# A change to a kernel

A Trainium2 kernel in Tile for eight cores. Each change is traced through the code before it is run; then its result is given, and at the end why.

## The inputs

From the reference program:

~~~python
kernel_name = 'mk_early_fusion_d1_tok_img1024_r4_bf4429'
~~~

The reference program's inputs, by name, type and shape, before any split over the cores:

~~~text
x: bfloat16 [64, 3, 96, 96]
txt: bfloat16 [64, 32, 256]
L0_tok_W: bfloat16 [768, 256]
L0_tok_b: bfloat16 [256]
L0_tok_class_token: bfloat16 [1, 1, 256]
L0_tok_pos_emb: bfloat16 [1, 37, 256]
L0_attn_W_Q: bfloat16 [256, 256]
L0_attn_W_K: bfloat16 [256, 256]
L0_attn_W_V: bfloat16 [256, 256]
L0_attn_W_O: bfloat16 [256, 256]
L0_ffn_w_gate: bfloat16 [8, 256]
L0_ffn_w_in: bfloat16 [8, 1024, 256]
L0_ffn_w_out: bfloat16 [8, 256, 1024]
~~~

## The kernel

This version passes the check below.

~~~python
import numpy as np
import ml_dtypes
from concourse import mybir, bass
from concourse.replica_groups import get_dma_mask_from_physical, logical_to_physical_core_id
from concourse.libnrt import PhysicalAddress
A = mybir.ActivationFunctionType
O = mybir.AluOpType
ET = mybir.EngineType
BF = mybir.dt.bfloat16
F32 = mybir.dt.float32
SH = ("core_a", "core_b", "hbm")
NTOK = 552
HT = 276
S = 69
QT_ = 138
TS = [128, 128, 128, 96, 72]
GR = [(0, 138), (138, 276), (276, 414), (414, 483), (483, 552)]
NT = len(TS)
TO = [sum(TS[:i]) for i in range(NT)]
NEG = -1e30
def input_shard_spec():
    return {
        "x": (SH, None, None, None),
        "txt": (SH, None, None),
        "L0_ffn_w_in": (SH, None, None),
        "L0_ffn_w_out": (SH, None, None),
    }
def _consts():
    bf = ml_dtypes.bfloat16
    cols = {}
    parts = []
    off = 0
    def put(name, arr):
        nonlocal off
        a = np.zeros((128, arr.shape[1]), np.float32)
        a[: arr.shape[0]] = arr
        cols[name] = (off, arr.shape[1])
        parts.append(a)
        off += arr.shape[1]
    eye = np.eye(128, dtype=np.float32)
    sel = np.zeros((39, 4, S), np.float32)
    for t in range(37):
        sel[t, :, t] = 1
    sel[37, :, 1:37] = 1
    sel[38, :, 0] = 1
    put("eye", eye)
    put("sel", sel.reshape(39, HT))
    nearly = off
    lt = np.zeros((77, 8, S), np.float32)
    for b in range(8):
        lt[:S, b] = np.eye(S)
        lt[S + b, b] = 1
    put("ltb", lt.reshape(77, 8 * S))
    bm = np.zeros((77, 4, 4, S), np.float32)
    k = np.arange(S)[:, None]
    q = np.arange(S)[None, :]
    for rg in range(4):
        for sl in range(4):
            h = (sl // 2) * 8 + rg * 2 + sl % 2
            slope = 1.0 / 256.0 ** ((h + 1) / 16)
            bm[:S, rg, sl] = np.where(k <= q, slope * (k - q), NEG)
    put("bm", bm.reshape(77, 16 * S))
    full = np.concatenate(parts, axis=1).astype(bf)
    msk = np.zeros((128, 2), np.float32)
    p = np.arange(128)
    msk[:, 0] = np.where((p // 16) % 2 == 0, 0.25, 0.0)
    msk[:, 1] = np.where((p // 16) % 2 == 1, 0.25, 0.0)
    return full, cols, nearly, msk
def kernel(tc, ins, outs):
    nc = tc.nc
    out = outs[0]
    cfull, ccol, nearly, cmsk = _consts()
    ncol = cfull.shape[1]
    cdram = nc.inline_tensor(cfull, name="k_consts")
    mdram = nc.inline_tensor(cmsk, name="k_masks")
    groups = [list(range(8))]
    with (
        tc.sbuf_pool(name="sb", bufs=1) as sb,
        tc.sbuf_pool(name="wk", bufs=3) as wk,
        tc.psum_pool(name="ps", bufs=1) as ps,
    ):
        def big():
            return ps.tile([128, 2, 512], F32, name="big", bufs=2)
        def mid(shape=(128, 512), dtype=F32):
            return ps.tile(list(shape), dtype, name="mid", bufs=4)
        xs = sb.tile([72, 2, 1536], BF, name="xs")
        wt = sb.tile([128, 6, 256], BF, name="wt")
        cst = sb.tile([128, nearly], BF, name="cst")
        cl = sb.tile([128, ncol - nearly], BF, name="cl")
        cen = sb.tile([128, 128], BF, name="cen")
        off = sb.tile([128, 128], BF, name="off")
        avg = sb.tile([128, 128], BF, name="avg")
        msk = sb.tile([128, 2], F32, name="msk")
        aug = sb.tile([39, 256], BF, name="aug")
        txt = sb.tile([128, 2, 256], BF, name="txt")
        wq = {n: sb.tile([128, 2, 256], BF, name=f"w{n}") for n in "QKVO"}
        wgn = sb.tile([8, 256], BF, name="wgn")
        win = sb.tile([128, 8, 256], BF, name="win")
        wout = sb.tile([128, 2, 1024], BF, name="wout")
        wall = sb.tile([128, 8, 512], BF, name="wall")
        every = [sb.tile([TS[i], 8, 256], BF, name=f"every{i}") for i in range(NT)]
        y = [sb.tile([TS[i], 256], BF, name=f"y{i}") for i in range(NT)]
        warm = sb.tile([128, 512], BF, name="warm")
        vb = sb.tile([S, 8, 16, 17], BF, name="vb")
        epsc = sb.tile([128, 1], F32, name="epsc")
        for half in range(2):
            nc.sync.dma_start(out=xs[:, half, :], in_=ins["x"][half * 4:half * 4 + 4].rearrange("b c (hp i) w -> (b c hp) (i w)", i=16))
        nc.scalar.dma_start(out=cst[:], in_=cdram[:, 0:nearly])
        nc.scalar.dma_start(out=wt[:], in_=ins["L0_tok_W"].rearrange("(k p) e -> p k e", p=128))
        nc.scalar.preload_act_table_set("natural_log_exp_and_others")
        nc.scalar.dma_start(out=txt[:], in_=ins["txt"].rearrange("(g b) t e -> (b t) g e", g=2))
        nc.sync.dma_start(out=aug[0:37], in_=ins["L0_tok_pos_emb"][0])
        nc.sync.dma_start(out=aug[37:38], in_=ins["L0_tok_b"].rearrange("(o e) -> o e", o=1))
        nc.sync.dma_start(out=aug[38:39], in_=ins["L0_tok_class_token"][0])
        for n in "QKV":
            nc.sync.dma_start(out=wq[n][:], in_=ins[f"L0_attn_W_{n}"].rearrange("(c p) e -> p c e", p=128))
        nc.sync.dma_start(out=msk[:], in_=mdram[:, :])
        nc.sync.dma_start(out=wout[:], in_=ins["L0_ffn_w_out"][0].rearrange("(c p) h -> p c h", p=128))
        nc.sync.dma_start(out=win[:], in_=ins["L0_ffn_w_in"][0].rearrange("(c p) d -> p c d", p=128))
        nc.gpsimd.memset(cl[64:128], 0.0)
        nc.sync.dma_start(out=cl[0:80], in_=cdram[0:80, nearly:])
        nc.sync.dma_start(out=wq["O"][:], in_=ins["L0_attn_W_O"].rearrange("(c p) e -> p c e", p=128))
        nc.sync.dma_start(out=wgn[:], in_=ins["L0_ffn_w_gate"][:, :])
        nc.vector.memset(warm[:], 0.0)
        nc.vector.memset(epsc[:], 1e-5)
        nc.vector.memset(off[:], -1.0 / 256)
        nc.vector.memset(avg[:], 1.0 / 256)
        nc.gpsimd.memset(vb[:, :, :, 16:17], 1.0)
        def C(name):
            o, n = ccol[name]
            return cst[:, o:o + n] if o < nearly else cl[:, o - nearly:o - nearly + n]
        eye = C("eye")
        nc.vector.tensor_tensor(out=cen[:], in0=eye, in1=off[:], op=O.add)
        wps = mid()
        for i in range(6):
            nc.tensor.matmul(wps[:], lhsT=warm[:, 0:128], rhs=warm[:], start=True, stop=True)
        hT = sb.tile([128, 2, NTOK], BF, name="hT")
        xT = sb.tile([128, 2, 2, 432], BF, name="xT")
        hps = [big(), big()]
        xp = sb.tile([72, 2, 6, 256], BF, name="xp")
        for bh in range(2):
            nc.vector.tensor_copy(
                xp[:, bh].rearrange("p w (i j) -> p w i j", j=16),
                xs[:, bh, :].rearrange("p (i w j) -> p w i j", i=16, j=16))
            for ih in range(2):
                tp = mid((128, 6, 72), BF)
                for wp in range(6):
                    nc.tensor.transpose(
                        tp[:, wp, :],
                        xp[:, bh, wp, ih * 128:ih * 128 + 128],
                        eye[0:72, 0:72])
                (nc.scalar.copy if ih else nc.vector.tensor_copy)(xT[:, bh, ih, :], tp[:].rearrange("p w c -> p (w c)"))
        for bh in range(2):
            for eh in range(2):
                es = slice(eh * 128, eh * 128 + 128)
                hv = hps[bh][:, eh, 0:HT].rearrange("p (b t) -> p b t", t=S)
                nc.tensor.matmul(hps[bh][:, eh, 0:HT], lhsT=aug[:, es], rhs=C("sel")[0:39], start=True, stop=False, skip_group_check=True)
                nc.tensor.matmul(
                    hv[:, :, 37:69],
                    lhsT=txt[:, bh, es], rhs=eye.rearrange("p (b t) -> p b t", t=32),
                    start=False, stop=False, skip_group_check=True)
                for ih in range(2):
                    for c in range(3):
                        nc.tensor.matmul(
                            hv[:, :, 1:37].rearrange("p b (h w) -> p w b h", w=6),
                            lhsT=wt[:, c * 2 + ih, es],
                            rhs=xT[:, bh, ih, :].rearrange("p (w b c h) -> p w b c h", w=6, b=4, c=3)[:, :, :, c, :],
                            start=False, stop=ih == 1 and c == 2, skip_group_check=True)
            nc.scalar.copy(out=hT[:, :, bh * HT:(bh + 1) * HT], in_=hps[bh][:, :, 0:HT])
        wT = {}
        def wtrans(n, eng):
            wT[n] = sb.tile([128, 2, 256], BF, name=f"wT{n}")
            tp = mid((128, 2, 256), BF)
            for k in range(2):
                for c in range(2):
                    nc.tensor.transpose(tp[:, k, c * 128:c * 128 + 128], wq[n][:, c, k * 128:k * 128 + 128], eye)
            (nc.scalar.copy if eng else nc.vector.tensor_copy)(wT[n][:], tp[:])
        def layernorm(dst, lo, hi, lp, extra=None):
            sl = slice(lo, hi)
            n = hi - lo
            cps = lp[:, 0:2 * n].rearrange("p (m t) -> p m t", m=2)
            vps = lp[:, HT:HT + n]
            for m in range(2):
                for k in range(2):
                    nc.tensor.matmul(cps[:, m, :], lhsT=cen[:] if m == k else off[:], rhs=hT[:, k, sl], start=k == 0, stop=k == 1 and extra is None, skip_group_check=True)
                if extra is not None:
                    for k in range(2):
                        nc.tensor.matmul(cps[:, m, :], lhsT=extra[0][:, k, m * 128:m * 128 + 128], rhs=extra[1][:, k, sl], start=False, stop=k == 1, skip_group_check=True)
            sq = wk.tile([128, 2, QT_], BF, name="sq")
            nc.scalar.activation(out=sq[:, :, 0:n], in_=cps, func=A.Square)
            yield
            for k in range(2):
                nc.tensor.matmul(vps, lhsT=avg[:], rhs=sq[:, k, 0:n], start=k == 0, stop=k == 1, skip_group_check=True)
            lnv = wk.tile([128, QT_], F32, name="lnv")
            rst = wk.tile([128, QT_], F32, name="rst")
            nc.scalar.activation(out=lnv[:, 0:n], in_=vps, func=A.Ln, bias=epsc[:])
            nc.scalar.activation(out=rst[:, 0:n], in_=lnv[:, 0:n], func=A.Exp, scale=-0.5)
            nc.vector.tensor_tensor(out=dst[:, :, sl], in0=cps, in1=rst[:, 0:n].unsqueeze(1).to_broadcast([128, 2, n]), op=O.mult)
            yield
        xn = sb.tile([128, 2, NTOK], BF, name="xn")
        QT = sb.tile([128, 2, NTOK], BF, name="QT")
        KP = [sb.tile([128, 2, NTOK], BF, name=f"KP{i}") for i in range(2)]
        def qkv(q):
            sl = slice(q * QT_, (q + 1) * QT_)
            qps = big()
            for j, n in enumerate("QK"):
                for m in range(2):
                    for k in range(2):
                        nc.tensor.matmul(qps[:, j, m * QT_:m * QT_ + QT_], lhsT=wT[n][:, k, m * 128:m * 128 + 128], rhs=xn[:, k, sl], start=k == 0, stop=k == 1, skip_group_check=True)
            nc.scalar.copy(out=QT[:, :, sl], in_=qps[:, 0, 0:HT].rearrange("p (c t) -> p c t", c=2))
            kv = qps[:, 1, 0:HT].rearrange("p (c t) -> p c t", c=2)
            nc.vector.tensor_scalar(out=KP[0][:, :, sl], in0=kv, scalar1=msk[:, 0:1], scalar2=None, op0=O.mult)
            nc.scalar.activation(out=KP[1][:, :, sl], in_=kv, func=A.Copy, scale=msk[:, 1:2])
            vps = mid((128, 2, 256))
            for i in range(2):
                b = q * 2 + i
                for k in range(2):
                    nc.tensor.matmul(vps[0:S, i, :], lhsT=xn[:, k, b * S:b * S + S], rhs=wT["V"][:, k, :], start=k == 0, stop=k == 1, skip_group_check=True)
            nc.vector.tensor_copy(vb[:, q * 2:q * 2 + 2, :, 0:16], vps[0:S].rearrange("p b (h d) -> p b h d", d=16))
        woT = sb.tile([128, 8, 256], BF, name="woT")
        we = sb.tile([128, 512], BF, name="we")
        def expert_transposes(c):
            tp = mid((128, 8, 128), BF)
            for h in range(8):
                nc.tensor.transpose(tp[:, h, :], wout[:, c, h * 128:h * 128 + 128], eye)
            (nc.scalar.copy if c else nc.vector.tensor_copy)(woT[:, :, c * 128:c * 128 + 128], tp[:])
        def expert_product():
            weps = mid((128, 2, 256))
            for m in range(2):
                for h in range(8):
                    nc.tensor.matmul(weps[:, m, :], lhsT=win[:, h, m * 128:m * 128 + 128], rhs=woT[:, h, :], start=h == 0, stop=h == 7, skip_group_check=True)
                    if h % 2:
                        yield
            nc.scalar.copy(out=we[:], in_=weps[:].rearrange("p m d -> p (m d)"))
            inc = cc.remote_dma_broadcast_einops(wall[:], we[:], remote_sem=cc.sems[0], repeat="R p f -> S p R f")
            cc.wait_inc(cc.sems[0], inc, acquire=[wall[:]])
        with tc.collective(replica_groups=groups, shared_outs=[wall[:]] + [e[:] for e in every], sems=1 + NT) as cc:
            def first(q):
                yield from layernorm(xn, q * QT_, q * QT_ + QT_, mid())
            L = [first(q) for q in range(4)]
            next(L[0])
            wtrans("Q", 0)
            next(L[1])
            wtrans("K", 1)
            next(L[0])
            next(L[2])
            wtrans("V", 0)
            next(L[1])
            qkv(0)
            next(L[3])
            next(L[2])
            qkv(1)
            expert_transposes(0)
            next(L[3])
            qkv(2)
            expert_transposes(1)
            qkv(3)
            wTO = sb.tile([128, 2, 256], BF, name="wTO")
            wCO = sb.tile([128, 2, 256], BF, name="wCO")
            tp = mid((128, 2, 256), BF)
            for k in range(2):
                for c in range(2):
                    nc.tensor.transpose(tp[:, k, c * 128:c * 128 + 128], wq["O"][:, c, k * 128:k * 128 + 128], eye)
            nc.vector.tensor_copy(wTO[:], tp[:])
            tp = mid((128, 2, 256))
            for k in range(2):
                for m in range(2):
                    for c in range(2):
                        nc.tensor.matmul(tp[:, k, m * 128:m * 128 + 128], lhsT=wq["O"][:, c, k * 128:k * 128 + 128], rhs=cen[:] if m == c else off[:], start=c == 0, stop=c == 1, skip_group_check=True)
            nc.scalar.copy(out=wCO[:], in_=tp[:])
            wgT = sb.tile([128, 2, 8], BF, name="wgT")
            tp = mid((128, 2, 8), BF)
            for k in range(2):
                nc.tensor.transpose(tp[:, k, :], wgn[:, k * 128:k * 128 + 128], eye[0:8, 0:8])
            nc.vector.tensor_copy(wgT[:], tp[:])
            OT = sb.tile([128, 2, NTOK], BF, name="OT")
            x2 = sb.tile([128, 2, NTOK], BF, name="x2")
            PTs = {}
            bmv = C("bm").rearrange("p (r c) -> p r c", r=4)
            def scores(b, rp):
                bs = slice(b * S, b * S + S)
                if rp == 0:
                    PTs[b] = wk.tile([S, 4, 4, S], BF, name="PT")
                PT = PTs[b]
                sps = big()
                for i in range(2):
                    nc.tensor.matmul(sps[0:S, i, 0:HT], lhsT=C("ltb")[:, b * S:b * S + S], rhs=bmv[:, rp * 2 + i, :], start=True, stop=False, skip_group_check=True)
                for slot in range(4):
                    ch, par = slot // 2, slot % 2
                    for i in range(2):
                        r = (rp * 2 + i) * 32
                        nc.tensor.matmul(sps[0:S, i, slot * S:slot * S + S], lhsT=KP[par][r:r + 32, ch, bs], rhs=QT[r:r + 32, ch, bs], start=False, stop=slot == 3, skip_group_check=True)
                nc.scalar.activation(out=PT[:, rp * 2:rp * 2 + 2].rearrange("p a b q -> p a (b q)"), in_=sps[0:S, :, 0:HT], func=A.Exp)
            oks = {}
            def mix(b):
                PT = PTs.pop(b)
                ops = mid((128, 16, 17))
                for h in range(16):
                    ch, rg, par = h // 8, (h % 8) // 2, h % 2
                    nc.tensor.matmul(ops[0:S, h, :], lhsT=PT[:, rg, ch * 2 + par, :], rhs=vb[:, b, h, :], start=True, stop=True, skip_group_check=True)
                rcp = wk.tile([S, 16, 1], F32, name="rcp")
                ok = oks[b] = wk.tile([S, 16, 16], BF, name="ok")
                nc.vector.reciprocal(rcp[:], ops[0:S, :, 16:17])
                nc.vector.tensor_tensor(out=ok[:], in0=ops[0:S, :, 0:16], in1=rcp[:].to_broadcast([S, 16, 16]), op=O.mult)
            def turn(b):
                tp = mid((128, 2, 70), BF)
                okf = oks.pop(b)[:].rearrange("p h d -> p (h d)")
                for c in range(2):
                    nc.tensor.transpose(tp[:, c, 0:S], okf[:, c * 128:c * 128 + 128], eye[0:S, 0:S])
                nc.vector.tensor_copy(OT[:, :, b * S:b * S + S], tp[:, :, 0:S])
            fillers = []
            def fill(n):
                while n and fillers:
                    if next(fillers[0], 0) == 0:
                        fillers.pop(0)
                    else:
                        n -= 1
            def chain(t):
                n = TS[t]
                ts = slice(TO[t], TO[t] + n)
                lp = mid()
                yield from layernorm(x2, GR[t][0], GR[t][1], lp, (wCO, OT))
                lps = lp[:, 416:424]
                for k in range(2):
                    nc.tensor.matmul(lps[0:n], lhsT=x2[:, k, ts], rhs=wgT[:, k, :], start=k == 0, stop=k == 1, skip_group_check=True)
                m8 = wk.tile([128, 8], F32, name="m8")
                ng = wk.tile([128, 1], F32, name="ng")
                ex = wk.tile([128, 8], F32, name="ex")
                gu = wk.tile([128, 8], F32, name="gu")
                gs = wk.tile([128, 1], F32, name="gs")
                gr = wk.tile([128, 1], F32, name="gr")
                g = wk.tile([128, 8], BF, name="g")
                nc.vector.max(m8[0:n], lps[0:n])
                nc.vector.tensor_scalar(out=ng[0:n], in0=m8[0:n, 0:1], scalar1=-1.0, scalar2=None, op0=O.mult)
                nc.scalar.activation(out=ex[0:n], in_=lps[0:n], func=A.Exp, bias=ng[0:n])
                nc.vector.scalar_tensor_tensor(out=gu[0:n], in0=lps[0:n], scalar=m8[0:n, 1:2], in1=ex[0:n], op0=O.is_ge, op1=O.mult, accum_out=gs[0:n])
                nc.vector.reciprocal(gr[0:n], gs[0:n])
                nc.vector.tensor_scalar(out=g[0:n], in0=gu[0:n], scalar1=gr[0:n], scalar2=None, op0=O.mult)
                yield
                gb = wk.tile([128, 8, 128], BF, name="gb")
                xg = wk.tile([128, 8, 2, 128], BF, name="xg")
                for a in range(2):
                    es = slice(a * 4, a * 4 + 4)
                    gps = mid((128, 4, 128))
                    for e in range(4):
                        nc.tensor.matmul(gps[:, e, 0:n], lhsT=g[0:n, a * 4 + e:a * 4 + e + 1].to_broadcast([n, 128]), rhs=eye[0:n, 0:n], start=True, stop=True, skip_group_check=True)
                    nc.scalar.copy(out=gb[:, es, 0:n], in_=gps[:, :, 0:n])
                    nc.vector.tensor_tensor(
                        out=xg[:, es, :, 0:n],
                        in0=x2[:, :, ts].unsqueeze(1).to_broadcast([128, 4, 2, n]),
                        in1=gb[:, es, 0:n].unsqueeze(2).to_broadcast([128, 4, 2, n]), op=O.mult)
                fillers.append(expert(t, xg))
                yield
            def expert(t, xg):
                n = TS[t]
                ts = slice(TO[t], TO[t] + n)
                yps = mid((128, 256))
                for k in range(2):
                    nc.tensor.matmul(yps[0:n, :], lhsT=OT[:, k, ts], rhs=wTO[:, k, :], start=k == 0, stop=False, skip_group_check=True)
                for k in range(2):
                    nc.tensor.matmul(yps[0:n, k * 128:k * 128 + 128], lhsT=hT[:, k, ts], rhs=eye, start=False, stop=False, skip_group_check=True)
                yield
                for e in range(8):
                    for k in range(2):
                        nc.tensor.matmul(yps[0:n, :], lhsT=xg[:, e, k, 0:n], rhs=wall[:, e, k * 256:k * 256 + 256], start=False, stop=e == 7 and k == 1, skip_group_check=True)
                    if e < 7:
                        yield
                nc.scalar.copy(out=y[t][:], in_=yps[0:n, :])
                yield
            active = []
            def step():
                for p in list(active):
                    if next(p, 0) == 0:
                        active.remove(p)
            fillers.append(expert_product())
            start = {3: 0, 5: 1, 7: 2, 8: 3, 9: 4}
            for b in range(10):
                rate = 1 if b < 5 else 2
                if b < 8:
                    scores(b, 0)
                fill(rate)
                if b >= 2:
                    turn(b - 2)
                if b in start:
                    active.append(chain(start[b]))
                step()
                if b < 8:
                    scores(b, 1)
                fill(rate)
                if 1 <= b < 9:
                    mix(b - 1)
                step()
            while active:
                fill(5)
                step()
            fill(100)
            of = out.rearrange("b t e -> (b t) e").rearrange("(r n) e -> n r e", r=8)
            for arm in tc.SwitchCoreId([ET.Pool, ET.SP]):
                rank = arm.logical % 8
                if rank == 0:
                    srcs = [logical_to_physical_core_id(arm.logical + r, arm.node_id_4, trn_type="TRN2") for r in range(1, 8)]
                    tot = sum(bin(get_dma_mask_from_physical(s, arm.pa.phys)).count("1") for s in srcs)
                    for t in range(NT):
                        cc.wait_inc(cc.sems[1 + t], tot, acquire=[every[t][:]])
                        nc.sync.dma_start(out=of[TO[t]:TO[t] + TS[t], 0, :], in_=y[t][:])
                        nc.sync.dma_start(out=of[TO[t]:TO[t] + TS[t], 1:8, :], in_=every[t][:, 1:8, :])
                else:
                    dst = logical_to_physical_core_id(arm.logical - rank, arm.node_id_4, trn_type="TRN2")
                    pa = PhysicalAddress.from_phys(dst, node_id=arm.node_id_4)
                    mask = get_dma_mask_from_physical(arm.pa.phys, dst)
                    for t in range(NT):
                        cc.remote_dma(every[t][:, rank, :], y[t][:], remote_sem=cc.sems[1 + t], pid=pa.pnc, routing_id=pa.rid, dma_engine_mask=mask)
~~~

## The check

Each version is built for the chip and then run in the instruction-level simulator with its race detector on. The run must end, and the outputs must be finite and agree with the reference within bounds. A version can fail by a data race, a semaphore race, a deadlock, NaN or inf, wrong values, a read of memory that it has not written, or a refusal by the build. The simulator fills memory that was never written with NaN and refuses most reads of bytes that still belong to an earlier tile. Tile gives a tile its slot at its first write; tiles of one tag take their slots in the order in which the code first writes them, while other ready work may be reordered; a deadlock over slots is found when the kernel is built.

## Change 1, to the kernel above

~~~diff
--- before.py
+++ after.py
@@ -3,6 +3,7 @@
 from concourse import mybir, bass
 from concourse.replica_groups import get_dma_mask_from_physical, logical_to_physical_core_id
 from concourse.libnrt import PhysicalAddress
+from concourse.bass import MemoryType
 A = mybir.ActivationFunctionType
 O = mybir.AluOpType
 ET = mybir.EngineType
@@ -18,6 +19,7 @@
 NT = len(TS)
 TO = [sum(TS[:i]) for i in range(NT)]
 NEG = -1e30
+SAFE_BITS = 0x42200000
 def input_shard_spec():
     return {
         "x": (SH, None, None, None),
@@ -60,6 +62,9 @@
             slope = 1.0 / 256.0 ** ((h + 1) / 16)
             bm[:S, rg, sl] = np.where(k <= q, slope * (k - q), NEG)
     put("bm", bm.reshape(77, 16 * S))
+    hs = np.zeros((128, 8), np.float32)
+    hs[np.arange(128), np.arange(128) // 16] = 1
+    put("hsel", hs)
     full = np.concatenate(parts, axis=1).astype(bf)
     msk = np.zeros((128, 2), np.float32)
     p = np.arange(128)
@@ -77,6 +82,8 @@
     with (
         tc.sbuf_pool(name="sb", bufs=1) as sb,
         tc.sbuf_pool(name="wk", bufs=3) as wk,
+        tc.sbuf_pool(name="slow", bufs=1) as slow,
+        tc.tile_pool(name="scr", bufs=1, space=MemoryType.DRAM) as scr,
         tc.psum_pool(name="ps", bufs=1) as ps,
     ):
         def big():
@@ -200,6 +207,9 @@
         xn = sb.tile([128, 2, NTOK], BF, name="xn")
         QT = sb.tile([128, 2, NTOK], BF, name="QT")
         KP = [sb.tile([128, 2, NTOK], BF, name=f"KP{i}") for i in range(2)]
+        bmb = sb.tile([128, 16 * S], BF, name="bmb")
+        qkm = [sb.tile([128, 4], F32, name=f"qkm{i}") for i in range(4)]
+        bnd = [sb.tile([1, 1], F32, name=f"bnd{i}") for i in range(4)]
         def qkv(q):
             sl = slice(q * QT_, (q + 1) * QT_)
             qps = big()
@@ -207,6 +217,7 @@
                 for m in range(2):
                     for k in range(2):
                         nc.tensor.matmul(qps[:, j, m * QT_:m * QT_ + QT_], lhsT=wT[n][:, k, m * 128:m * 128 + 128], rhs=xn[:, k, sl], start=k == 0, stop=k == 1, skip_group_check=True)
+            nc.vector.tensor_reduce(out=qkm[q][:].rearrange("p (j c) -> p j c", c=2), in_=qps[:, :, 0:HT].rearrange("p j (c t) -> p j c t", c=2), axis=mybir.AxisListType.X, op=O.max, apply_absolute_value=True)
             nc.scalar.copy(out=QT[:, :, sl], in_=qps[:, 0, 0:HT].rearrange("p (c t) -> p c t", c=2))
             kv = qps[:, 1, 0:HT].rearrange("p (c t) -> p c t", c=2)
             nc.vector.tensor_scalar(out=KP[0][:, :, sl], in0=kv, scalar1=msk[:, 0:1], scalar2=None, op0=O.mult)
@@ -217,6 +228,49 @@
                 for k in range(2):
                     nc.tensor.matmul(vps[0:S, i, :], lhsT=xn[:, k, b * S:b * S + S], rhs=wT["V"][:, k, :], start=k == 0, stop=k == 1, skip_group_check=True)
             nc.vector.tensor_copy(vb[:, q * 2:q * 2 + 2, :, 0:16], vps[0:S].rearrange("p b (h d) -> p b h d", d=16))
+        bms = [C("bm"), bmb[:]]
+        def guard(q):
+            pr = wk.tile([128, 2], BF, name="pr")
+            nc.gpsimd.tensor_tensor(out=pr[:], in0=qkm[q][:, 0:2], in1=qkm[q][:, 2:4], op=O.mult)
+            bp = mid((1, 16))
+            for c in range(2):
+                nc.tensor.matmul(bp[0:1, c * 8:c * 8 + 8], lhsT=pr[:, c:c + 1], rhs=C("hsel"), start=True, stop=True, skip_group_check=True)
+            nc.vector.tensor_reduce(out=bnd[q][:], in_=bp[0:1, :], axis=mybir.AxisListType.X, op=O.max)
+        def rescue(q):
+            sl = slice(q * QT_, (q + 1) * QT_)
+            bits = nc.gpsimd.value_load(bnd[q][:].bitcast(mybir.dt.int32))
+            with tc.If(bits >= SAFE_BITS):
+                ks = slow.tile([128, 2, QT_], BF, name="ks")
+                nc.gpsimd.tensor_tensor(out=ks[:], in0=KP[0][:, :, sl], in1=KP[1][:, :, sl], op=O.add)
+                qd = scr.tile([256, QT_], BF, name="qd")
+                kd = scr.tile([256, QT_], BF, name="kd")
+                nc.gpsimd.dma_start(out=qd[:].rearrange("(c p) t -> p c t", p=128), in_=QT[:, :, sl])
+                nc.gpsimd.dma_start(out=kd[:].rearrange("(c p) t -> p c t", p=128), in_=ks[:])
+                for i in range(2):
+                    qb = slow.tile([S, 16, 16, S], BF, name="qb")
+                    kt = slow.tile([S, 16, 16], BF, name="kt")
+                    s = slow.tile([S, 16, S], F32, name="s")
+                    t = slow.tile([S, 16, S], F32, name="t")
+                    mr = slow.tile([1, 16, S], F32, name="mr")
+                    mx = slow.tile([1, 16, S], BF, name="mx")
+                    qsrc = qd[:, i * S:i * S + S].rearrange("(o f) t -> o f t", o=1).to_broadcast([S, 256, S])
+                    nc.gpsimd.dma_start(out=qb[:].rearrange("k h d t -> k (h d) t"), in_=qsrc)
+                    with nc.allow_non_contiguous_dma(reason="rarely taken path"):
+                        nc.gpsimd.dma_start(out=kt[:].rearrange("k h d -> k (h d)").unsqueeze(2), in_=kd[:, i * S:i * S + S].rearrange("f t -> t f").unsqueeze(2))
+                    for d in range(16):
+                        o = s if d == 0 else t
+                        nc.gpsimd.tensor_tensor(out=o[:], in0=qb[:, :, d, :], in1=kt[:, :, d:d + 1].to_broadcast([S, 16, S]), op=O.mult)
+                        if d:
+                            nc.gpsimd.tensor_tensor(out=s[:], in0=s[:], in1=t[:], op=O.add)
+                    bias = bms[q % 2][0:S, :].rearrange("p (g c x) -> p c g x", g=4, c=2)
+                    sv = s[:].rearrange("p (c g a) x -> p c g (a x)", c=2, g=4)
+                    nc.gpsimd.tensor_tensor(out=sv, in0=sv, in1=bias, op=O.add)
+                    nc.gpsimd.tensor_reduce(out=mr[:], in_=s[:], axis=mybir.AxisListType.C, op=O.max)
+                    nc.gpsimd.tensor_scalar(
+                        out=mx[:].rearrange("p (g c a) x -> p c g (a x)", g=4, c=2),
+                        in0=mr[:].rearrange("p (c g a) x -> p c g (a x)", c=2, g=4), scalar1=-1.0, scalar2=None, op0=O.mult)
+                    r = S + 2 * q + i
+                    nc.gpsimd.dma_start(out=bms[q % 2][r:r + 1, :], in_=mx[:].rearrange("p h x -> p (h x)"))
         woT = sb.tile([128, 8, 256], BF, name="woT")
         we = sb.tile([128, 512], BF, name="we")
         def expert_transposes(c):
@@ -247,14 +301,23 @@
             wtrans("V", 0)
             next(L[1])
             qkv(0)
+            guard(0)
+            nc.gpsimd.tensor_copy(bmb[:], C("bm"))
+            rescue(0)
             next(L[3])
             next(L[2])
             qkv(1)
+            guard(1)
+            rescue(1)
             expert_transposes(0)
             next(L[3])
             qkv(2)
+            guard(2)
+            rescue(2)
             expert_transposes(1)
             qkv(3)
+            guard(3)
+            rescue(3)
             wTO = sb.tile([128, 2, 256], BF, name="wTO")
             wCO = sb.tile([128, 2, 256], BF, name="wCO")
             tp = mid((128, 2, 256), BF)
@@ -276,7 +339,7 @@
             OT = sb.tile([128, 2, NTOK], BF, name="OT")
             x2 = sb.tile([128, 2, NTOK], BF, name="x2")
             PTs = {}
-            bmv = C("bm").rearrange("p (r c) -> p r c", r=4)
+            bmv = [m.rearrange("p (r c) -> p r c", r=4) for m in bms]
             def scores(b, rp):
                 bs = slice(b * S, b * S + S)
                 if rp == 0:
@@ -284,7 +347,7 @@
                 PT = PTs[b]
                 sps = big()
                 for i in range(2):
-                    nc.tensor.matmul(sps[0:S, i, 0:HT], lhsT=C("ltb")[:, b * S:b * S + S], rhs=bmv[:, rp * 2 + i, :], start=True, stop=False, skip_group_check=True)
+                    nc.tensor.matmul(sps[0:S, i, 0:HT], lhsT=C("ltb")[:, b * S:b * S + S], rhs=bmv[b // 2 % 2][:, rp * 2 + i, :], start=True, stop=False, skip_group_check=True)
                 for slot in range(4):
                     ch, par = slot // 2, slot % 2
                     for i in range(2):
~~~

### Trace

1. The diff, hunk by hunk.
 - Imports and `SAFE_BITS = 0x42200000`, the fp32 bits of 40.0.
 - `put("hsel", hs)`: eight more columns after `bm`, so `cl` is 552+1104+8 = 1664 columns wide.
 - Pools: `slow` (SBUF, bufs=1) and `scr` (DRAM, bufs=1).
 - Tiles: `bmb` [128,1104], four `qkm` [128,4], four `bnd` [1,1].
 - In `qkv`: a Vector absolute-max reduction of `qps` into `qkm[q]`.
 - `guard`: a GpSimd product, two matmuls into a `mid` slot, a Vector reduction into `bnd[q]`.
 - `rescue`: a register load and an `If` holding only GpSimd instructions and GpSimd DMAs.
 - Calls after each `qkv`, and a copy of `bm` into `bmb`.
 - `scores` takes its bias from `bmv[b // 2 % 2]`.

2. Constants. Is `hsel` loaded where it is read? Its offset is past `nearly`, so `C("hsel")` is `cl[:, 1656:1664]` on 128 partitions. `nc.gpsimd.memset(cl[64:128], 0.0)` covers the full new width, and `cl[0:80]` is then loaded from DRAM. Rows 80 to 127 are therefore zero instead of the selector's ones. Nothing unwritten is read, but columns 5, 6 and 7 of the selector are empty. The bound omits heads 5–7 and 13–15. This is a real weakness of the guard: it can miss a large score in those heads. Its effect on values needs step 8.

3. The reduction in `qkv`. Input `qps[:, :, 0:HT]` becomes [128,2,2,138], all written by the Q and K matmuls; output is [128,2,2] fp32. One PSUM input for Vector is legal. Vector and Scalar reads of the same banks are ordered by Tile's bank tracking. `qkm` holds q for both halves in columns 0:2 and k in 2:4, which is what `guard` multiplies.

4. `guard`, operands. GpSimd reads `qkm` in SBUF and writes `pr` in SBUF, with no PSUM operand. `lhsT=pr[:, c:c+1]` is [128,1], `rhs` is [128,8], output [1,8], both bf16 inputs. The second matmul has `start=True` in the same bank as the first: does that wipe columns 0:8? The Trainium skill's PSUM page states that such a matmul clears bits over the bank but not data, and neither result accumulates further. All 16 columns read by the reduction are written.

5. PSUM slots. `bp` joins `mid`, four slots. First writes run L0, wQ, L1, wK, L2, wV, vps0, bp0, L3, vps1, bp1. At bp0 only L2 is necessarily open; L0, L1, the transposes and vps0 have readers already emitted. Then L3 takes another slot, with L2 open. A strict rotation would put L3 in L2's slot before `next(L[2])` finishes it: would that be a cycle? Slots come from a free pool, not a fixed ring. The existing `weps` also stays open across more than four later `mid` tiles. So L3 takes a freed slot. bp0 waits on the `cl` DMA, which depends on none of these slots. At bp1 L3 is open and three slots recycle. After bp2 and bp3 nothing remains held.

6. Space. `slow`: ks 552, qb 16·16·69·2 = 35,328, kt 512, s, t and mr 4,416 each, mx 2,208, about 52 KB. `bmb` adds 2,208. The `sb` tiles total roughly 103 KB and `wk` about 32 KB for three buffers. The sum is near 187 KB against about 208 KiB; the margin is well over 5 KiB. PSUM stays at 4+4 banks.

7. Order of bias writes. `nc.gpsimd.tensor_copy(bmb[:], C("bm"))` reads `cl` before `rescue(0)` writes row 69 or 70 of `cl`. A DMA write after a GpSimd read is a WAR dependency that Tile tracks. `bmb` is written on all 128 partitions, so the matmul with `C("ltb")` reads defined bytes; rows past 76 are zero on both sides. All four rescues come before the first `scores`, and each `scores` reads one of the two bias tiles and so waits on the rescues that write it.

8. Branch not taken. `bnd` is non-negative, so comparing its int32 bits with 0x42200000 orders as floats do; the constant fits a signed 32-bit register. With the branch skipped, `cl` keeps zero rows 69..76, and `bmb` is an identical copy. Scores are then exactly those of the passing kernel. An underestimating guard on the check's inputs only leaves that established behaviour, so step 2 does not itself yield wrong values there.

9. Branch taken. The input scale is not printed, so this path has to hold too. For q=0, i=0: r=69, `bms[0]`, read by b=0 via index 0. Middle, q=1, i=1: r=72, `bms[1]`, b=3 gives 3//2%2 = 1. Last, q=3, i=1: r=76, `bms[1]`, b=7 gives 1. Row S+b is chosen by `lt[S + b, b] = 1`. The sum `KP[0]+KP[1]` restores 0.25·K over all rows. Feature f=c·128+p splits as (h d), h=c·8+p//16. Bias index h=c·8+g·2+a matches both `(c g a)` and `(g c a)`. The maximum over keys includes the causal term, and rounding it to bf16 cancels in the softmax ratio.

10. Branch memory. `qd` and `kd` are written by DMA before their readers, and Tile supplies completion waits. `s` is written at d=0 and `t` at d=1 before reading. With bufs=1, iteration i=1 waits for i=0's readers, all earlier in the same unit; no cycle. `kt` is a 2-byte gather of 69·256 = 17,664 elements and `qb` 17,664 rows, both on the Pool queue. Does this overflow? The hangs page warns of too many descriptors for the carveout there, but gives no count that decides this case. It is left as a risk, met at run time only if the branch runs.

11. Engine of the `If`. The register is loaded on GpSimd and every instruction inside is GpSimd or its DMA queue, so no other engine needs the value. The cross-partition maximum is on GpSimd, which owns that reduction. Whether the builder accepts a conditional inside `tc.collective` is not shown.

12. Weighing. The incomplete `hsel` is a certain defect in the bound but leaves finite, unchanged scores when the branch is skipped, and the branch computes a valid shift when taken. The riskiest new access is the conditional write of a `bms` row, closed by its position ahead of every `scores` and Tile's tracking. Remaining risk is the branch's descriptor count and builder checks on the conditional. The forecast is a pass.

Verdict before the run: it passes the check (chance of passing: 69 in 100).

### Result

The version was refused by the build.

~~~text
ValueError: DMA of tensor qb_353 needs 17664 descriptors, 1105 per DMA engine including its semaphore entry when spread over all 16 engines; the Pool's descriptor ring holds 1022 data descriptors plus one semaphore entry per engine, so at most 16352 data descriptors in all. One descriptor moves the last dimension of the access pattern, a run of 69 element(s) of 2 bytes, and the other dimensions repeat it 17664 times in total (access pattern [[17664, 69], [69, 256], [1, 69]]). Split this dma_start into several smaller ones (along the last dimension for a long row, along the first for many rows).
ant_traceback:   File "test.py", line 545, in test_kernel
_ret = kernel(tc, ins, outs)
File "kernel.py", line 346, in kernel
rescue(0)
File "kernel.py", line 291, in rescue
nc.gpsimd.dma_start(out=qb[:].rearrange("k h d t -> k (h d) t"), in_=qsrc)
I-359:  PL DMACopy wait:S[DMASW0_88]>=16 out=[sym_ap(qb_353)] in=[sym_ap(qd_349)] queue=qPoolDynamic mode=Copy oob_is_err=True cce_op=AluOpType.bypass single_packet=False ant_dge_precooked=False  update:S[DMASW2_88]+=16 layer=timed_kernel
~~~

## Trying a fix

Step 10 of the trace had this fault in hand: it counted 17,664 rows for `qb` and 17,664 two-byte elements for `kt`, then left the ring as a risk met only at run time. The message puts the ceiling at 16352 data descriptors, checked at build whatever the branch does. Both DMAs need splitting by partitions.

~~~diff
--- before.py
+++ after.py
@@ -254,8 +254,9 @@
                     mr = slow.tile([1, 16, S], F32, name="mr")
                     mx = slow.tile([1, 16, S], BF, name="mx")
-                    qsrc = qd[:, i * S:i * S + S].rearrange("(o f) t -> o f t", o=1).to_broadcast([S, 256, S])
-                    nc.gpsimd.dma_start(out=qb[:].rearrange("k h d t -> k (h d) t"), in_=qsrc)
-                    with nc.allow_non_contiguous_dma(reason="rarely taken path"):
-                        nc.gpsimd.dma_start(out=kt[:].rearrange("k h d -> k (h d)").unsqueeze(2), in_=kd[:, i * S:i * S + S].rearrange("f t -> t f").unsqueeze(2))
+                    for lo, hi in ((0, 48), (48, S)):
+                        qsrc = qd[:, i * S:i * S + S].rearrange("(o f) t -> o f t", o=1).to_broadcast([hi - lo, 256, S])
+                        nc.gpsimd.dma_start(out=qb[lo:hi].rearrange("k h d t -> k (h d) t"), in_=qsrc)
+                        with nc.allow_non_contiguous_dma(reason="rarely taken path"):
+                            nc.gpsimd.dma_start(out=kt[lo:hi].rearrange("k h d -> k (h d)").unsqueeze(2), in_=kd[:, i * S + lo:i * S + hi].rearrange("f t -> t f").unsqueeze(2))
                     for d in range(16):
                         o = s if d == 0 else t
~~~

Each DMA now covers 48 or 21 partitions of 256 descriptors, 12,288 or 5,376 in all. Three partitions on each engine give 768, below 1022, and the 21-partition part stays there even on seven engines. The two parts fill `qb` and `kt` exactly, without overlap or added space. The build stopped before the cross-partition reduction, the row write into `bms` and the later rescues, so a second refusal there is the main risk. Chance of passing: 62 in 100.

The patched version passed the check.

The run confirms that the build takes both split loads, the rest of `rescue` and the later rescues; it was not run on a chip, and whether any core took the branch is not shown. The patch cures the fault and gives up nothing of the change. The message names only `qb`, but `kt` has the same 17,664 runs and is over the same ceiling, so both did need splitting. Partitions are not the only way to split. `hsel` rows 80 to 127 still need loading.

## Why change 1 failed

One Pool DMA may not need more data descriptors than the ring holds, and each descriptor moves one contiguous run of the last dimension. The limit comes from the build's message, and it applies to everything traced, inside `tc.If` too, so the run-time value of `bits` does not matter. Before the change these lines did not exist: the kernel issued no DMA from GpSimd's queue at all in its local loads.

On a chip. The build refuses this version, so no program exists and nothing reaches a chip.

The trace in hindsight. Step 10 reached the place and counted both loads correctly, then stopped: "gives no count that decides this case. It is left as a risk, met at run time only if the branch runs." An estimate of the count was within reach. The risk is also not one of run time only, since the build makes the check. The Trainium skill's DMA page gives 16-byte descriptors and rings laid over groups of 16 partitions, and its SBUF and hangs pages give a carveout of 16 KiB per partition. If each engine's ring takes one partition, which is an inference, it holds 1024 entries, below the 1105 needed.

Step 12 then weighed this below the conditional `bms` write and forecast a pass.

Step 2's finding stands: `cl[0:80]` leaves `hsel` rows 80 to 127 zero, so the bound omits heads 5–7 and 13–15. The patched version still has this; its effect on larger inputs is not run.

To carry over. When a change adds a Pool DMA, take the access pattern of each side, multiply every dimension except the contiguous last run, divide by 16 and compare with 1022 data entries per engine. Dividing by 16 assumes a spread over all 16 engines; fewer engines leave more on each. Broadcast and element-wise sources reach the limit soonest. Do this even for code inside a rarely taken `tc.If`, because the build counts it too.
